# A change to a kernel

A Trainium2 kernel in Tile for eight cores. Each change is traced through the code before it is run; then its result is given, and at the end why.

## The inputs

From the reference program:

~~~python
kernel_name = 'mk_seq_postln_d1_jaxref_r8_56b916'
_drawn_inputs = setup_float32
def setup_float32(seed: int=0):
    np.random.seed(seed)
    _w = jnp.asarray
    def _L0_attn_setup():
        import jax, jax.numpy as jnp
        import numpy as np
        D_MODEL = 256
        N_QUERY = 4
        N_HEAD = 8
        D_HEAD = D_MODEL // (N_QUERY * N_HEAD)
        D_KV = D_HEAD * N_HEAD
        BATCH, SEQ = (2, 256)
        key = jax.random.key(0)
        ks = jax.random.split(key, 5)
        w_scale = 1.0 / np.sqrt(D_MODEL).astype(np.float32)
        x = jax.random.normal(ks[0], (BATCH, SEQ, D_MODEL), jnp.float32)
        Wq = jax.random.normal(ks[1], (D_MODEL, D_MODEL), jnp.float32) * w_scale
        Wk = jax.random.normal(ks[2], (D_KV, D_MODEL), jnp.float32) * w_scale
        Wv = jax.random.normal(ks[3], (D_KV, D_MODEL), jnp.float32) * w_scale
        memory = jax.random.normal(ks[4], (D_KV, D_KV), jnp.float32) * 0.02
        memory_norm = jnp.ones((D_KV, 1), jnp.float32)
        memory_weight = jnp.ones((1,), jnp.float32)
        return dict(x=x, Wq=Wq, Wk=Wk, Wv=Wv, memory=memory, memory_norm=memory_norm, memory_weight=memory_weight)
    _L0_attn_in = _L0_attn_setup()
    def _L0_ffn_setup():
        import jax, jax.numpy as jnp
        import numpy as np
        D_MODEL = 256
        D_EXPERT = 1024
        EPS = 1e-08
        def ternary_quant(w):
            scale = jnp.mean(jnp.abs(w)) + EPS
            q = jnp.clip(jnp.round(w / scale), -1.0, 1.0) * scale
            return w + jax.lax.stop_gradient(q - w)
        key = jax.random.key(0)
        k_x, k_up, k_gate, k_down = jax.random.split(key, 4)
        std_in = 1.0 / np.sqrt(D_MODEL)
        std_exp = 1.0 / np.sqrt(D_EXPERT)
        return {'x': jax.random.normal(k_x, (4, 256, D_MODEL), dtype=jnp.float32), 'W_up': jax.random.normal(k_up, (D_EXPERT, D_MODEL), dtype=jnp.float32) * std_in, 'W_gate': jax.random.normal(k_gate, (D_EXPERT, D_MODEL), dtype=jnp.float32) * std_in, 'W_down': jax.random.normal(k_down, (D_MODEL, D_EXPERT), dtype=jnp.float32) * std_exp}
    _L0_ffn_in = _L0_ffn_setup()
    _d = {'L0_attn_x': _L0_attn_in['x'], 'L0_attn_Wq': _L0_attn_in['Wq'], 'L0_attn_Wk': _L0_attn_in['Wk'], 'L0_attn_Wv': _L0_attn_in['Wv'], 'L0_attn_memory': _L0_attn_in['memory'], 'L0_attn_memory_norm': _L0_attn_in['memory_norm'], 'L0_attn_memory_weight': _L0_attn_in['memory_weight'], 'L0_ffn_W_up': _L0_ffn_in['W_up'], 'L0_ffn_W_gate': _L0_ffn_in['W_gate'], 'L0_ffn_W_down': _L0_ffn_in['W_down']}
    _x0 = _d['L0_attn_x']
    _d['L0_attn_x'] = jax.random.normal(jax.random.fold_in(jax.random.key(0), 1), (2, 1024, 256), dtype=_x0.dtype)
    del _x0
    return _d
def setup_float32(seed=0):
    import zlib
    import numpy as np
    out = dict(_drawn_inputs(seed))
    spreads = {'L0_attn_memory_norm': (1.0, 0.2)}
    factors = {}
    for name, (base, spread) in spreads.items():
        noise = np.random.default_rng([zlib.crc32(name.encode()), seed]).standard_normal(out[name].shape)
        drawn = base * np.exp(spread * noise) if base else spread * noise
        out[name] = jnp.asarray(drawn.astype(out[name].dtype))
    for name, factor in factors.items():
        out[name] = (out[name] * factor).astype(out[name].dtype)
    return out
def setup_inputs():
    return {k: jnp.asarray(v).astype(jnp.bfloat16) for k, v in setup_float32(0).items()}
~~~

## The kernel

This version passes the check below.

~~~python
import concourse.bass as bass
import concourse.tile as tile
from concourse import mybir
from concourse.libnrt import (
    PhysicalAddress,
    get_dma_mask_from_physical,
    logical_to_physical_core_id,
)
from concourse.masks import make_identity
FP32 = mybir.dt.float32
BF16 = mybir.dt.bfloat16
I32 = mybir.dt.int32
ALU = mybir.AluOpType
AF = mybir.ActivationFunctionType
AX = mybir.AxisListType
ENG = mybir.EngineType
NH, NQ, DH, D, T, E = 8, 4, 8, 256, 1024, 1024
SCALE = float(DH) ** -0.5
def input_shard_spec():
    return {"L0_attn_x": ("core_a", None, None)}
def compute(nc, tc, ins, yall, cp, wp, ppool, ps_o, ps_m):
    x = ins["L0_attn_x"]
    wq, wk, wv = ins["L0_attn_Wq"], ins["L0_attn_Wk"], ins["L0_attn_Wv"]
    mem, mnorm, mweight = ins["L0_attn_memory"], ins["L0_attn_memory_norm"], ins["L0_attn_memory_weight"]
    wup, wgate, wdown = ins["L0_ffn_W_up"], ins["L0_ffn_W_gate"], ins["L0_ffn_W_down"]
    V, S, P, G, SP = nc.vector, nc.scalar, nc.tensor, nc.gpsimd, nc.sync
    xs = cp.tile([128, 4, 2, D], BF16, name="xs")
    wqs = cp.tile([128, 2, D], BF16, name="wqs")
    wks = cp.tile([64, D], BF16, name="wks")
    wvs = cp.tile([64, D], BF16, name="wvs")
    mem2b = cp.tile([128, 2, 65], BF16, name="mem2b")
    mw = cp.tile([128, 1], BF16, name="mw")
    ident = cp.tile([128, 128], BF16, name="ident")
    wqp = cp.tile([128, 2, NQ, 2, 128], BF16, name="wqp")
    wkp = cp.tile([128, 2, 2, 128], BF16, name="wkp")
    va = cp.tile([128, 8, NH, DH + 1], BF16, name="va")
    ones = cp.tile([128, 128], FP32, name="ones")
    wut = cp.tile([128, 2, E], BF16, name="wut")
    wgt = cp.tile([128, 2, E], BF16, name="wgt")
    wdt = cp.tile([128, 8, D], BF16, name="wdt")
    S.dma_start(out=wqs[:], in_=wq[:, :].rearrange("(o p) d -> p o d", p=128))
    S.dma_start(out=wks[:], in_=wk[:, :])
    S.preload_act_table(AF.Exp)
    wz = cp.tile([128, 128], BF16, name="wz")
    V.memset(wz[:].bitcast(I32), 0)
    V.memset(wqp[:].bitcast(I32), 0)
    make_identity(nc, ident[:])
    G.memset(wkp[:], 0.0)
    G.dma_start(out=wvs[:], in_=wv[:, :])
    G.memset(va[:, :, :, DH : DH + 1], 1.0)
    G.memset(ones[:], 1.0)
    G.dma_start(out=mw[:], in_=mweight[None, :].to_broadcast([128, 1]))
    mem2 = cp.tile([128, 2, 65], FP32, name="mem2")
    G.memset(mem2b[:], 0.0)
    for o in range(2):
        G.dma_start(out=mem2b[o * 64 : o * 64 + 64, o, 0:64], in_=mem[:, :])
        G.dma_start(out=mem2b[o * 64 : o * 64 + 64, o, 64:65], in_=mnorm[:, :])
    G.tensor_copy(mem2[:], mem2b[:])
    j = SP.partition_id() & 3
    for c in range(4):
        off = ((j + c) & 3) * 256
        SP.dma_start(
            out=xs[:, c, :, :],
            in_=x[0, bass.ds(off, 256), :].rearrange("(t p) d -> p t d", p=128),
        )
    SP.dma_start_transpose(out=wut[:], in_=wup[:, :])
    SP.dma_start_transpose(out=wgt[:], in_=wgate[:, :])
    SP.dma_start_transpose(out=wdt[:], in_=wdown[:, :])
    wvt = cp.tile([128, 2, 64], BF16, name="wvt")
    xt = cp.tile([128, 8, 2, 128], BF16, name="xt")
    kp = cp.tile([128, 2, T], BF16, name="kp")
    qp = cp.tile([128, 2, 2, NQ, 128], BF16, name="qp")
    hpool = tc.tile_pool(name="ps_h", bufs=1, space=bass.MemoryType.PSUM)
    ps_h = hpool.__enter__()
    hb = [ps_h.tile([128, 512], FP32, name="hb%d" % n) for n in range(6)]
    ho = ps_o.tile([128, 512], FP32, name="ho", tag="o")
    wqT = [hb[n][:, 0:128].bitcast(BF16) for n in (0, 1)]
    xT = [hb[n][:, 0:128].bitcast(BF16).rearrange("p (dh t) -> p dh t", dh=2) for n in (2, 3)]
    q0 = [hb[n][:, 0:256] for n in (4, 5)]
    k0 = [hb[n][:, 128:256] for n in (0, 3)]
    wkT = ho[:, 0:64].bitcast(BF16).rearrange("p (dh q) -> p dh q", dh=2)
    hm = ps_m.tile([128, 512], FP32, name="m", tag="m")
    def warm_head(n):
        for _ in range(n):
            P.matmul(hm[:, 0:128], wz[:], wz[:], start=True, stop=True)
    warm_head(19)
    for dh in range(2):
        for o in range(2):
            P.transpose(
                wqT[dh][:, o * 128 : (o + 1) * 128], wqs[:, o, dh * 128 : (dh + 1) * 128], ident[:]
            )
    wqp_v = wqp[:].rearrange("p dh q g (r i) -> p dh (q g r) i", r=4)
    V.tensor_copy(wqp_v[:, 0, :, 0:8], wqT[0].rearrange("p (n i) -> p n i", i=8))
    S.copy(wqp_v[:, 1, :, 0:8], wqT[1].rearrange("p (n i) -> p n i", i=8))
    wqc = cp.tile([128, 2, D], BF16, name="wqc")
    G.tensor_copy(wqc[:].rearrange("p dh (n i) -> p dh n i", i=8), wqp_v[:, :, :, 0:8])
    for dh in range(2):
        P.transpose(wkT[:, dh, :], wks[:, dh * 128 : (dh + 1) * 128], ident[0:64, 0:64])
    V.tensor_copy(
        wkp[:].rearrange("p dh g (r i) -> p (dh g r) i", r=4)[:, :, 0:8],
        wkT.rearrange("p dh (n i) -> p (dh n) i", i=8),
    )
    warm_head(4)
    def x_transpose(dst, c, t):
        for dh in range(2):
            P.transpose(dst[:, dh, :], xs[:, c, t, dh * 128 : (dh + 1) * 128], ident[:])
    def k_proj(dst, g, lo, n):
        for dh in range(2):
            P.matmul(
                dst.rearrange("p (t s) -> p t s", t=n),
                wkp[:, dh, g, :],
                xt[:, lo : lo + n, dh, :],
                start=dh == 0,
                stop=dh == 1,
            )
    def q_proj(dst, g, b, qs=range(NQ)):
        for k, q in enumerate(qs):
            for dh in range(2):
                P.matmul(
                    dst[:, k * 128 : (k + 1) * 128],
                    wqp[:, dh, q, g, :],
                    xt[:, b, dh, :],
                    start=dh == 0,
                    stop=dh == 1,
                )
    def v_proj(dst, c):
        for t in range(2):
            for dh in range(2):
                P.matmul(
                    dst[:, t * 64 : (t + 1) * 64],
                    xt[:, c * 2 + t, dh, :],
                    wvt[:, dh, :],
                    start=dh == 0,
                    stop=dh == 1,
                )
    def v_evac(src, c):
        V.tensor_copy(
            va[:, 2 * c : 2 * c + 2, :, 0:8], src.rearrange("p (t h i) -> p t h i", t=2, h=NH)
        )
    x_transpose(xT[0], 0, 0)
    x_transpose(xT[1], 0, 1)
    S.copy(xt[:, 0], xT[0])
    V.tensor_copy(xt[:, 1], xT[1])
    warm_head(4)
    k_proj(k0[0], 0, 0, 1)
    q_proj(q0[0], 0, 0, (0, 1))
    V.tensor_copy(kp[:, 0, 0:128], k0[0])
    q_proj(q0[1], 0, 0, (2, 3))
    k_proj(k0[1], 0, 1, 1)
    V.tensor_copy(qp[:, 0, 0, 0:2, :], q0[0].rearrange("p (q s) -> p q s", q=2))
    S.copy(qp[:, 0, 0, 2:4, :], q0[1].rearrange("p (q s) -> p q s", q=2))
    V.tensor_copy(kp[:, 0, 128:256], k0[1])
    hpool.__exit__(None, None, None)
    order = [
        (t, h) for c in range(4) for g in range(2) for t in (2 * c, 2 * c + 1) for h in range(4 * g, 4 * g + 4)
    ]
    units = [(0, t, h) for t, h in order]
    units += [(1, t, h) for t in range(8) for h in range(4)]
    left = {4: 0, 5: 0, 6: 0, 7: 0}
    a, b = (4, 5, 7), (4, 5, 6)
    for hs in (a, b, a, b, (5, 6, 7), (4, 6, 7), a, b, a, (6, 7, 6), (7, 6)):
        for h in hs:
            units.append((1, left[h], h))
            left[h] += 1
    groups = [units[u : u + 3] for u in range(0, len(units), 3)]
    NG = len(groups)
    sc, pts, ops = {}, {}, {}
    spool = tc.tile_pool(name="ps_s", bufs=2, space=bass.MemoryType.PSUM, reuse_waits="tile")
    ps_s = spool.__enter__()
    def scores(i):
        sc[i] = ps_s.tile([128, 1536], FP32, name="sps", tag="s")
        for k, (b, t, h) in enumerate(groups[i]):
            g, r = h // 4, h % 4
            P.matmul(
                sc[i][:, k * 512 : (k + 1) * 512],
                kp[32 * r : 32 * r + 32, g, t * 128 : (t + 1) * 128],
                qp[32 * r : 32 * r + 32, g, b, :, :],
                start=True,
                stop=True,
            )
    def expo(i):
        n = len(groups[i]) * 512
        pts[i] = ppool.tile([128, 1536], BF16, name="pt")
        S.activation(pts[i][:, 0:n], sc[i][:, 0:n], AF.Exp, scale=SCALE)
    def pv(i, only=None):
        for k, (b, t, h) in enumerate(groups[i]):
            if only is not None and b != only:
                continue
            first = b not in ops
            if first:
                ops[b] = ps_o.tile([128, 512], FP32, name="ops", tag="o")
            for q in range(NQ):
                o = (h * NQ + q) * (DH + 1)
                P.matmul(
                    ops[b][:, o : o + DH + 1],
                    pts[i][:, k * 512 + q * 128 : k * 512 + (q + 1) * 128],
                    va[:, t, h, :],
                    start=first and q == 0,
                    stop=t == 7,
                    skip_group_check=True,
                )
    scores(0)
    m = ps_m.tile([128, 512], FP32, name="m", tag="m")
    k_proj(m[:, 0:256], 1, 0, 2)
    V.tensor_copy(kp[:, 1, 0:256], m[:, 0:256])
    scores(1)
    for n, pool in ((0, ps_o), (1, ps_m)):
        q1 = pool.tile([128, 512], FP32, name="q1", tag="o" if n == 0 else "m")
        q_proj(q1, 1, 0, (2 * n, 2 * n + 1))
        V.tensor_copy(
            qp[:, 1, 0, 2 * n : 2 * n + 2, :], q1[:, 0:256].rearrange("p (q s) -> p q s", q=2)
        )
    slots = {i: [] for i in range(NG)}
    def xchunk(c, vc, wv_too=False):
        mm = ps_m.tile([128, 512], FP32, name="m", tag="m")
        xTc = mm[:, 0:256].bitcast(BF16).rearrange("p (t dh s) -> p t dh s", t=2, dh=2)
        wvT = mm[:, 384:448].bitcast(BF16).rearrange("p (dh q) -> p dh q", dh=2)
        if vc is not None:
            v_proj(mm[:, 256:384], vc)
        if wv_too:
            for dh in range(2):
                P.transpose(wvT[:, dh, :], wvs[:, dh * 128 : (dh + 1) * 128], ident[0:64, 0:64])
        if c is not None:
            for t in range(2):
                x_transpose(xTc[:, t], c, t)
            V.tensor_copy(xt[:, 2 * c : 2 * c + 2], xTc)
        if wv_too:
            V.tensor_copy(wvt[:], wvT)
        if vc is not None:
            v_evac(mm[:, 256:384], vc)
    def kchunk(c, g, vc=None):
        mm = ps_m.tile([128, 512], FP32, name="m", tag="m")
        if vc is not None:
            v_proj(mm[:, 256:384], vc)
        k_proj(mm[:, 0:256], g, 2 * c, 2)
        if vc is not None:
            v_evac(mm[:, 256:384], vc)
        V.tensor_copy(kp[:, g, c * 256 : (c + 1) * 256], mm[:, 0:256])
    slots[0].append(lambda: xchunk(1, None, True))
    slots[1].append(lambda: kchunk(1, 0, 0))
    slots[2].append(lambda: kchunk(1, 1))
    slots[4].append(lambda: xchunk(2, 1))
    slots[5].append(lambda: kchunk(2, 0))
    slots[6].append(lambda: kchunk(2, 1))
    slots[8].append(lambda: xchunk(3, 2))
    slots[9].append(lambda: kchunk(3, 0))
    slots[10].append(lambda: kchunk(3, 1, 3))
    def qb(g):
        mm = ps_m.tile([128, 512], FP32, name="m", tag="m")
        q_proj(mm, g, 1)
        V.tensor_copy(qp[:, g, 1, :, :], mm[:].rearrange("p (q s) -> p q s", q=NQ))
    slots[12].append(lambda: qb(0))
    slots[14].append(lambda: qb(1))
    sg = cp.tile([128, 2, 256], FP32, name="sg")
    qe = cp.tile([128, 2, 256], FP32, name="qe")
    base = cp.tile([128, 2, D], FP32, name="base")
    wmix = cp.tile([128, 1], FP32, name="wmix")
    wcmp = cp.tile([128, 1], FP32, name="wcmp")
    held = {}
    def qc(o):
        if o == 0:
            held["qc"] = ps_m.tile([128, 512], FP32, name="m", tag="m")
        for dh in range(2):
            P.matmul(
                held["qc"][:, o * 256 : (o + 1) * 256].rearrange("p (t s) -> p t s", t=2),
                wqc[:, dh, o * 128 : (o + 1) * 128],
                xt[:, 0:2, dh, :],
                start=dh == 0,
                stop=dh == 1,
            )
    def elu():
        mm = held["qc"][:].rearrange("p (o s) -> p o s", o=2)
        th = cp.tile([128, 1], FP32, name="th")
        S.activation(th[:], mw[:], AF.Tanh, scale=0.5)
        S.activation(qe[:], mm, AF.Exp)
        V.tensor_scalar(wmix[:], th[:], 0.5, 0.5, ALU.mult, ALU.add)
        V.tensor_scalar(wcmp[:], th[:], -0.5, 0.5, ALU.mult, ALU.add)
        V.tensor_scalar(qe[:], qe[:], 1.0, -1.0, ALU.min, ALU.add)
        V.scalar_tensor_tensor(sg[:], mm, 0.0, qe[:], ALU.max, ALU.add)
    def amem_half(b, o):
        if o == 0:
            held["am"] = ps_m.tile([128, 512], FP32, name="m", tag="m")
        P.matmul(
            held["am"][:, o * 130 : (o + 1) * 130],
            sg[:, o, b * 128 : (b + 1) * 128],
            mem2[:].rearrange("p o f -> p (o f)"),
            start=True,
            stop=True,
        )
    def amem(b):
        amem_half(b, 1)
        av = held["am"][:, 0:260].rearrange("p (q f) -> p q f", q=NQ)
        rd = wp.tile([128, NQ], FP32, name="rd")
        V.reciprocal(rd[:], av[:, :, 64])
        V.tensor_scalar(rd[:], rd[:], wmix[:], None, ALU.mult)
        bv = base[:, b, :].rearrange("p (h q i) -> p q h i", h=NH, q=NQ)
        V.tensor_tensor(
            bv,
            av[:, :, 0:64].rearrange("p q (h i) -> p q h i", h=NH),
            rd[:].unsqueeze(2).unsqueeze(3).to_broadcast([128, NQ, NH, DH]),
            ALU.mult,
        )
        V.tensor_tensor(bv, bv, xs[:, 0, b, :].rearrange("p (q h i) -> p q h i", q=NQ, h=NH), ALU.add)
    slots[16].append(lambda: (qc(0), qc(1)))
    slots[18].append(elu)
    for b in range(2):
        slots[19 + 2 * b].append(lambda b=b: (amem_half(b, 0), amem(b)))
    red = cp.tile([128, 12], FP32, name="red")
    scl = cp.tile([128, 3], FP32, name="scl")
    thr = cp.tile([128, 3], FP32, name="thr")
    nthr = cp.tile([128, 3], FP32, name="nthr")
    hsu = cp.tile([128, 1], FP32, name="hsu")
    call = cp.tile([128, 1], FP32, name="call")
    sgd = cp.tile([128, 1], FP32, name="sgd")
    wts = (wut, wgt, wdt)
    tu = cp.tile([128, 2, E], BF16, name="tu")
    tg = cp.tile([128, 2, E], BF16, name="tg")
    td = cp.tile([128, 8, D], BF16, name="td")
    terns = (tu, tg, td)
    def flat(t):
        return t[:].rearrange("p a b -> p (a b)")
    def abs_piece(k, i):
        V.tensor_reduce(
            red[:, k * 4 + i : k * 4 + i + 1],
            flat(wts[k])[:, i * 512 : (i + 1) * 512],
            AX.X,
            ALU.add,
            apply_absolute_value=True,
        )
    for n, s0 in enumerate((3, 3, 4, 5, 6, 7, 7, 8, 9, 10, 11, 11)):
        slots[s0].append(lambda n=n: abs_piece(n // 4, n % 4))
    def scales():
        mm = ps_m.tile([128, 512], FP32, name="m", tag="m")
        P.matmul(mm[:, 0:12], ones[:], red[:], start=True, stop=True)
        V.tensor_reduce(scl[:], mm[:, 0:12].rearrange("p (k i) -> p k i", k=3), AX.X, ALU.add)
        V.tensor_scalar(scl[:], scl[:], 1.0 / (D * E), 1e-8, ALU.mult, ALU.add)
        V.tensor_scalar(thr[:], scl[:], 0.5, None, ALU.mult)
        V.tensor_scalar(nthr[:], scl[:], -0.5, None, ALU.mult)
        V.tensor_copy(hsu[:], thr[:, 0:1])
        V.tensor_tensor(sgd[:], scl[:, 1:2], scl[:, 2:3], ALU.mult)
        V.tensor_tensor(call[:], sgd[:], hsu[:], ALU.mult)
    def ternary(k, i):
        n = wts[k].shape[1] if k < 2 else 4
        if k < 2:
            w, o = wts[k][:, :, i * 512 : (i + 1) * 512], terns[k][:, :, i * 512 : (i + 1) * 512]
        else:
            w, o = wts[k][:, i * 4 : (i + 1) * 4, :], terns[k][:, i * 4 : (i + 1) * 4, :]
        neg = wp.tile([128, 1024], BF16, name="neg")
        nv = neg[:].rearrange("p (a b) -> p a b", a=n)
        V.tensor_scalar(nv, w, nthr[:, k : k + 1], None, ALU.is_lt)
        V.tensor_scalar(o, w, thr[:, k : k + 1], None, ALU.is_gt)
        V.tensor_tensor(o, o, nv, ALU.subtract)
    slots[15].append(scales)
    for s0, k, i in ((17, 0, 0), (20, 1, 0), (24, 0, 1), (26, 1, 1), (30, 2, 0), (32, 2, 1)):
        slots[s0].append(lambda k=k, i=i: ternary(k, i))
    eps = cp.tile([128, 1], FP32, name="eps")
    G.memset(eps[:], 1e-5)
    def sqrt_act(ag, tag):
        v = wp.tile([128, 1], FP32, name="v" + tag)
        S.activation(v[:], ag[:, 1:2], AF.Sqrt, bias=eps[:])
        return v
    def rstd(ag, r, tag, X=V):
        v = wp.tile([128, 1], FP32, name="v" + tag)
        w = wp.tile([128, 1], FP32, name="w" + tag)
        y0 = wp.tile([128, 1], FP32, name="ya" + tag)
        y1 = wp.tile([128, 1], FP32, name="yb" + tag)
        a0 = wp.tile([128, 1], FP32, name="aa" + tag)
        a1 = wp.tile([128, 1], FP32, name="ab" + tag)
        X.tensor_scalar(v[:], ag[:, 1:2], 1e-5, None, ALU.add)
        X.tensor_scalar(
            y0[:].bitcast(I32), v[:].bitcast(I32), -0.5, float(0x5F3759DF), ALU.mult, ALU.add
        )
        X.tensor_scalar(w[:], v[:], 0.0625, None, ALU.mult)
        X.tensor_scalar(a0[:], y0[:], v[:], y0[:], ALU.mult, ALU.mult)
        X.tensor_scalar(y1[:], a0[:], -3.0, y0[:], ALU.add, ALU.mult)
        X.tensor_scalar(a1[:], y1[:], w[:], y1[:], ALU.mult, ALU.mult)
        X.tensor_scalar(r, a1[:], -0.75, y1[:], ALU.add, ALU.mult)
    rec_all = cp.tile([128, 2, NQ * NH], FP32, name="rec_all")
    zs = cp.tile([128, 2, D], FP32, name="zs")
    ags = cp.tile([128, 2, 2], FP32, name="ags")
    rs = cp.tile([128, 2], FP32, name="rs")
    class Tail:
        def __init__(self, b, silu=False):
            self.t = {}
            self.silu = silu
            self.dps = None
            self.xr = None
            self.z, self.ag2, self.r2 = zs[:, b, :], ags[:, b, :], rs[:, b : b + 1]
            self.rec, self.base, self.y = rec_all[:, b, :], base[:, b, :], yall[:, b, :]
        def norm1_part(self, o, h0=0, h1=NH, st0=0):
            if self.xr is None:
                self.xr = wp.tile([128, D], FP32, name="xr")
                self.st = wp.tile([128, 18], FP32, name="sta")
                self.c = 0
            lo, hi, m = h0 * NQ, h1 * NQ, (h1 - h0) * NQ
            rec = self.rec[:, lo:hi]
            ov = o.rearrange("p (n e) -> p n e", e=DH + 1)[:, lo:hi, :]
            xr = self.xr[:, lo * DH : hi * DH]
            V.reciprocal(rec, ov[:, :, DH])
            V.scalar_tensor_tensor(
                xr.rearrange("p (n i) -> p n i", i=DH),
                ov[:, :, 0:DH],
                wcmp[:],
                rec.unsqueeze(2).to_broadcast([128, m, DH]),
                ALU.mult,
                ALU.mult,
            )
            V.tensor_tensor(xr, xr, self.base[:, lo * DH : hi * DH], ALU.add)
            if st0 is not None:
                xs0 = self.xr[:, st0 * NQ * DH : hi * DH]
                V.bn_stats(self.st[:, 6 * self.c : 6 * self.c + 6], xs0)
                self.c += 1
        def norm1_apply(self, d):
            V.tensor_scalar(
                d.rearrange("p (q h i) -> p h q i", q=NQ, h=NH),
                self.xr[:].rearrange("p (h q i) -> p h q i", q=NQ, h=NH),
                self.ag[:, 0:1],
                self.r[:],
                ALU.subtract,
                ALU.mult,
            )
        def norm1_b(self):
            self.ag = wp.tile([128, 2], FP32, name="aga")
            self.r = wp.tile([128, 1], FP32, name="yca")
            V.bn_aggr(self.ag[:], self.st[:, 0 : 6 * self.c])
            if self.silu:
                v = sqrt_act(self.ag[:], "a")
                V.reciprocal(self.r[:], v[:])
            else:
                rstd(self.ag[:], self.r[:], "a")
            self.x1b = wp.tile([128, D], BF16, name="x1b")
            self.norm1_apply(self.x1b[:])
        def norm1_x(self):
            self.x1 = wp.tile([128, D], FP32, name="x1")
            self.norm1_apply(self.x1[:])
        def trans(self):
            tps = ps_m.tile([128, 512], FP32, name="m", tag="m")
            tv = tps[:, 0:128].bitcast(BF16)
            for dh in range(2):
                P.transpose(
                    tv[:, dh * 128 : (dh + 1) * 128], self.x1b[:, dh * 128 : (dh + 1) * 128], ident[:]
                )
            self.x1t = wp.tile([128, 2, 128], BF16, name="x1t")
            V.tensor_copy(self.x1t[:], tv.rearrange("p (a s) -> p a s", a=2))
            self.hid = wp.tile([128, 8, 128], BF16, name="hid")
            return tps
        def up(self, e0, n):
            f = ps_m.tile([128, 512], FP32, name="m", tag="m")
            u, g = f[:, 0 : n * 128], f[:, 256 : 256 + n * 128]
            self.up_part(tu, e0, n, u)
            self.up_part(tg, e0, n, g)
            self.t[e0] = (u, g)
        def up_part(self, w, e0, n, dst):
            for k in range(n):
                for dh in range(2):
                    P.matmul(
                        dst[:, k * 128 : (k + 1) * 128],
                        w[:, dh, (e0 + k) * 128 : (e0 + k + 1) * 128],
                        self.x1t[:, dh, :],
                        start=dh == 0,
                        stop=dh == 1,
                    )
        def act(self, e0, n=2):
            u, g = self.t[e0]
            t = wp.tile([128, 512], FP32, name="t", bufs=4)
            tv = t[:, 0 : n * 128]
            if self.silu:
                S.activation(tv, u, AF.Silu, scale=scl[:, 0:1])
            else:
                S.activation(tv, u, AF.Tanh, scale=hsu[:])
                V.scalar_tensor_tensor(tv, tv, 1.0, u, ALU.add, ALU.mult)
            V.tensor_tensor(
                self.hid[:, e0 : e0 + n, :].rearrange("p a s -> p (a s)"), tv, g, ALU.mult
            )
        def down(self, ks):
            if 0 in ks and self.dps is None:
                self.dps = ps_m.tile([128, 512], FP32, name="m", tag="m")
            for k in ks:
                P.matmul(
                    self.dps[:, 0:256], self.hid[:, k, :], td[:, k, :], start=k == 0, stop=k == 7
                )
        def norm2_stats(self):
            V.scalar_tensor_tensor(
                self.z, self.dps[:, 0:256], (sgd if self.silu else call)[:], self.x1[:], ALU.mult, ALU.add
            )
            self.st2 = wp.tile([128, 6], FP32, name="stb")
            V.bn_stats(self.st2[:], self.z)
        def norm2_apply(self, X=V):
            X.tensor_scalar(self.y, self.z, self.ag2[:, 0:1], self.r2, ALU.subtract, ALU.mult)
    ta, tb = Tail(0), Tail(1, silu=True)
    def warm(n):
        mm = ps_m.tile([128, 512], FP32, name="m", tag="m")
        for _ in range(n):
            P.matmul(mm[:], tu[:, 0, 0:128], tu[:, 0, 0:512], start=True, stop=True)
    slots[26].append(ta.trans)
    for n in range(4):
        slots[27 + 2 * n].append(lambda n=n: ta.up(2 * n, 2))
        slots[29 + 2 * n].insert(0, lambda n=n: ta.act(2 * n))
    for n in range(3):
        slots[36 + n].append(lambda n=n: ta.down(range(8)[3 * n : 3 * n + 3]))
    slots[38].append(ta.norm2_stats)
    slots[38].append(lambda: V.bn_aggr(ta.ag2, ta.st2[:]))
    def finish_a():
        rstd(ta.ag2, ta.r2, "c", G)
        ta.norm2_apply(G)
    slots[39].append(finish_a)
    ok = cp.tile([128, 2 * NQ * NH], FP32, name="ok")
    flags = cp.tile([1, 2], I32, name="flags")
    cnt = cp.tile([1, 2], FP32, name="cnt")
    def safe_rows(b):
        n = NQ * NH
        low = wp.tile([128, NQ * NH], FP32, name="low")
        o = ok[:, b * n : (b + 1) * n]
        G.tensor_scalar(low[:], rec_all[:, b, :], 1e20, None, ALU.is_le)
        G.tensor_scalar(o, rec_all[:, b, :], 1e-20, None, ALU.is_ge)
        G.tensor_tensor(o, o, low[:], ALU.mult)
        G.tensor_reduce(cnt[0:1, b : b + 1], o, AX.XYZWC, ALU.add)
        if b == 1:
            G.tensor_tensor(cnt[0:1, 1:2], cnt[0:1, 0:1], cnt[0:1, 1:2], ALU.add)
        G.tensor_copy(flags[0:1, b : b + 1], cnt[0:1, b : b + 1])
    yield
    for i in range(NG):
        expo(i)
        if i == NG - 3:
            pv(i - 1)
            pv(i)
        if i + 2 < NG:
            scores(i + 2)
        for f in slots[i]:
            f()
        if 2 <= i <= 16:
            pv(i - 2)
        if i == 22:
            pv(21, only=0)
            ta.norm1_part(ops[0][:, 0:288])
            ta.norm1_b()
            ta.norm1_x()
            safe_rows(0)
        elif 16 <= i < NG - 3:
            if i == 23:
                pv(21, only=1)
            pv(i - 1)
        if i == 36:
            tb.norm1_part(ops[1][:, 0:288], 0, 4)
        if i == NG - 3:
            tb.norm1_part(ops[1][:, 0:288], 4, 6, 4)
            yield nc.values_load(flags[0:1, 0:1], engines=(ENG.Pool,), min_val=0, max_val=4096)
        if i > NG - 3:
            pv(i)
    def recompute(ps_f):
        kf = cp.tile([8, NH, T], BF16, name="kf")
        qf = cp.tile([8, NH, 2, NQ * 128], BF16, name="qf")
        kv = kf[:].rearrange("p (g r) t -> p g r t", g=2)
        qv = qf[:].rearrange("p (g r) b s -> p g r b s", g=2)
        for r in range(4):
            rows = slice(32 * r, 32 * r + 8)
            SP.dma_start(out=kv[:, :, r, :], in_=kp[rows, :, :])
            SP.dma_start(out=qv[:, :, r, :, :], in_=qp[rows].rearrange("p g b q s -> p g b (q s)"))
        kfl = kf[:].rearrange("p h t -> p (h t)")
        qfl = qf[:].rearrange("p h b s -> p (h b s)")
        vfl = va[:].rearrange("p t h e -> p t (h e)")
        with tc.For_i(0, 2) as b:
            osb = cp.tile([128, NQ * NH * (DH + 1)], FP32, name="osb")
            with tc.For_i(0, NH) as h:
                for q in range(NQ):
                    sp = ps_f.tile([128, 1024], FP32, name="sp")
                    for n in range(2):
                        P.matmul(
                            sp[:, n * 512 : (n + 1) * 512],
                            qfl[:, bass.ds(h * 1024 + b * 512 + q * 128, 128)],
                            kfl[:, bass.ds(h * 1024 + n * 512, 512)],
                            start=True,
                            stop=True,
                        )
                    mx = wp.tile([128, 1], FP32, name="fmx")
                    V.tensor_reduce(mx[:], sp[:], AX.X, ALU.max)
                    V.tensor_scalar(mx[:], mx[:], -SCALE, None, ALU.mult)
                    pr = wp.tile([128, 1024], BF16, name="fpr")
                    S.activation(pr[:], sp[:], AF.Exp, scale=SCALE, bias=mx[:])
                    tp = ps_f.tile([128, 1024], BF16, name="tp")
                    for t in range(8):
                        ts = slice(t * 128, (t + 1) * 128)
                        P.transpose(tp[:, ts], pr[:, ts], ident[:])
                    pT = wp.tile([128, 1024], BF16, name="fpT")
                    V.tensor_copy(pT[:], tp[:])
                    po = ps_f.tile([128, 512], FP32, name="po")
                    for t in range(8):
                        P.matmul(
                            po[:, 0 : DH + 1],
                            pT[:, t * 128 : (t + 1) * 128],
                            vfl[:, t, bass.ds(h * (DH + 1), DH + 1)],
                            start=t == 0,
                            stop=t == 7,
                        )
                    V.tensor_copy(
                        osb[:, bass.ds(h * NQ * (DH + 1) + q * (DH + 1), DH + 1)], po[:, 0 : DH + 1]
                    )
            tl = Tail(0)
            tl.base = base[:].rearrange("p b d -> p (b d)")[:, bass.ds(b * D, D)]
            tl.y = yall[:].rearrange("p b d -> p (b d)")[:, bass.ds(b * D, D)]
            tl.z = zs[:].rearrange("p b d -> p (b d)")[:, bass.ds(b * D, D)]
            tl.ag2 = ags[:].rearrange("p b d -> p (b d)")[:, bass.ds(b * 2, 2)]
            tl.r2 = rs[:, bass.ds(b, 1)]
            tl.norm1_part(osb[:])
            tl.norm1_b()
            tl.norm1_x()
            tl.trans()
            for e0 in range(0, 8, 2):
                tl.up(e0, 2)
                tl.act(e0)
            tl.down(range(8))
            tl.norm2_stats()
            V.bn_aggr(tl.ag2, tl.st2[:])
            rstd(tl.ag2, tl.r2, "b")
            tl.norm2_apply()
        V.memset(tb.dps[:, 0:256], 0.0)
        V.tensor_copy(tb.x1[:], zs[:, 1, :])
    spool.__exit__(None, None, None)
    S.preload_act_table_set("sqrt_and_others")
    tb.norm1_part(ops[1][:, 0:288], 6, 8, 6)
    safe_rows(1)
    tb.norm1_b()
    S.preload_act_table_set("silu_and_others")
    warm(6)
    tpool = tc.tile_pool(name="ps_t", bufs=1, space=bass.MemoryType.PSUM, reuse_waits="tile")
    ps_t = tpool.__enter__()
    tb.trans()
    tb.norm1_x()
    tb.dps = ps_o.tile([128, 512], FP32, name="fo", tag="o")
    f = [ps_t.tile([128, 512], FP32, name="f%d" % n) for n in range(6)]
    for k, (e0, n) in enumerate(((0, 2), (2, 4), (6, 2))):
        tb.up_part(tu, e0, n, f[2 * k])
        if k == 1:
            tb.up_part(tg, 0, 2, f[1])
    tb.up_part(tg, 2, 4, f[3])
    tb.up_part(tg, 6, 2, f[5])
    for k, (e0, n) in enumerate(((0, 2), (2, 4), (6, 2))):
        tb.t[e0] = (f[2 * k][:, 0 : n * 128], f[2 * k + 1][:, 0 : n * 128])
        tb.act(e0, n)
        tb.down(range(e0, e0 + n))
    tpool.__exit__(None, None, None)
    nok = nc.values_load(flags[0:1, 1:2], min_val=0, max_val=8192)
    with tc.If(nok < 8192, preferred_fallthrough_block=False):
        with tc.tile_pool(name="ps_f", bufs=1, space=bass.MemoryType.PSUM) as ps_f:
            recompute(ps_f)
    S.preload_act_table_set("sqrt_and_others")
    tb.norm2_stats()
    V.bn_aggr(tb.ag2, tb.st2[:])
    V.reciprocal(tb.r2, sqrt_act(tb.ag2, "b")[:])
    tb.norm2_apply()
def kernel(tc, ins, outs):
    nc = tc.nc
    out = outs[0]
    with (
        tc.tile_pool(name="const", bufs=1) as cp,
        tc.tile_pool(name="work", bufs=2) as wp,
        tc.tile_pool(name="pp", bufs=5) as ppool,
        tc.tile_pool(name="ps_o", bufs=1, space=bass.MemoryType.PSUM) as ps_o,
        tc.tile_pool(name="ps_m", bufs=1, space=bass.MemoryType.PSUM) as ps_m,
    ):
        recv = cp.tile([128, 2, 8, D], BF16, name="recv")
        yall = cp.tile([128, 2, D], BF16, name="yall")
        out_v = out[:, :, :].flatten_outer_dims().rearrange("(r b p) d -> p b r d", b=2, p=128)
        with (
            tc.manual_schedule(engines={ENG.PE, ENG.Activation, ENG.DVE, ENG.Pool, ENG.SP}),
        ):
            stages = compute(nc, tc, ins, yall, cp, wp, ppool, ps_o, ps_m)
            next(stages)
            with tc.collective(replica_groups=[list(range(8))], shared_outs=[recv[:]], sems=2) as cc:
                nok0 = next(stages)
                gather(tc, cc, 0, nok0, nc, out_v, recv, yall)
                for _ in stages:
                    pass
                gather(tc, cc, 1, nok0, nc, out_v, recv, yall)
def gather(tc, cc, b, nok0, nc, out_v, recv, yall):
    for arm in tc.SwitchCoreId([ENG.Pool, ENG.SP] + ([ENG.Activation] if b else [])):
        node = arm.pa.node_id
        rank = arm.logical % 8
        root = logical_to_physical_core_id(arm.logical - rank, node, trn_type="TRN2")
        if rank == 0:
            if b == 0:
                cc.wait_entry_barrier(synchronizes=[recv[:]])
            else:
                for bb in (1, 0):
                    nc.scalar.dma_start(out=out_v[:, bb, 0, :], in_=yall[:, bb, :])
            total = 0
            for rr in range(1, 8):
                src = logical_to_physical_core_id(arm.logical + rr, node, trn_type="TRN2")
                total += bin(get_dma_mask_from_physical(src, root)).count("1")
            cc.wait_inc(cc.sems[b], total, acquire=[recv[:, b]])
            nc.sync.dma_start(out=out_v[:, b, 1:8, :], in_=recv[:, b, 1:8, :])
        else:
            me = arm.pa.phys
            pa = PhysicalAddress.from_phys(root, node_id=node)
            def send(bb):
                cc.remote_dma(
                    recv[:, bb, rank, :],
                    yall[:, bb, :],
                    remote_sem=cc.sems[bb],
                    pid=pa.pnc,
                    routing_id=pa.rid,
                    dma_engine_mask=get_dma_mask_from_physical(me, root),
                )
            if b == 0:
                with tc.If(nok0 >= 4096):
                    send(0)
                cc.rebase()
            else:
                send(1)
                with tc.If(nok0 < 4096):
                    send(0)
~~~

## The check

Each version is built for the chip and then run in the instruction-level simulator with its race detector on. The run must end, and the outputs must be finite and agree with the reference within bounds. A version can fail by a data race, a semaphore race, a deadlock, NaN or inf, wrong values, a read of memory that it has not written, or a refusal by the build. The simulator fills memory that was never written with NaN and refuses most reads of bytes that still belong to an earlier tile. Tile gives a tile its slot at its first write; tiles of one tag take their slots in the order in which the code first writes them, while other ready work may be reordered; a deadlock over slots is found when the kernel is built. The race detector takes semaphore waits and drains, with what follows from them, as order. Queue order serves between TensorE's matmuls and transposes, except in the row-tile case below; on another engine it does not order a compute instruction's write after an earlier compute instruction's read, whatever the distance. It also counts as data races, when nothing orders them, two engines on one PSUM bank and 32-partition quadrant, reads included; two matmuls from different row tiles of one tiling mode into one bank and quadrant; and two Pool instructions in which different Q7 cores both read or both write the same 16 partitions, the cores being counted from each operand's start partition. A wait on an engine's compute instruction covers its earlier compute instructions. Most reads of SBUF or PSUM bytes last written under another tensor's name are refused, padding included.

## Change 1, to the kernel above

~~~diff
--- before.py
+++ after.py
@@ -301,10 +301,10 @@
             ALU.mult,
         )
         V.tensor_tensor(bv, bv, xs[:, 0, b, :].rearrange("p (q h i) -> p q h i", q=NQ, h=NH), ALU.add)
-    slots[16].append(lambda: (qc(0), qc(1)))
-    slots[18].append(elu)
+    slots[15].append(lambda: (qc(0), qc(1)))
+    slots[17].append(elu)
     for b in range(2):
-        slots[19 + 2 * b].append(lambda b=b: (amem_half(b, 0), amem(b)))
+        slots[18 + 2 * b].append(lambda b=b: (amem_half(b, 0), amem(b)))
     red = cp.tile([128, 12], FP32, name="red")
     scl = cp.tile([128, 3], FP32, name="scl")
     thr = cp.tile([128, 3], FP32, name="thr")
@@ -350,8 +350,8 @@
         V.tensor_scalar(nv, w, nthr[:, k : k + 1], None, ALU.is_lt)
         V.tensor_scalar(o, w, thr[:, k : k + 1], None, ALU.is_gt)
         V.tensor_tensor(o, o, nv, ALU.subtract)
-    slots[15].append(scales)
-    for s0, k, i in ((17, 0, 0), (20, 1, 0), (24, 0, 1), (26, 1, 1), (30, 2, 0), (32, 2, 1)):
+    slots[16].append(scales)
+    for s0, k, i in ((17, 0, 0), (19, 1, 0), (25, 0, 1), (27, 1, 1), (29, 2, 0), (31, 2, 1)):
         slots[s0].append(lambda k=k, i=i: ternary(k, i))
     eps = cp.tile([128, 1], FP32, name="eps")
     G.memset(eps[:], 1e-5)
@@ -492,32 +492,32 @@
         mm = ps_m.tile([128, 512], FP32, name="m", tag="m")
         for _ in range(n):
             P.matmul(mm[:], tu[:, 0, 0:128], tu[:, 0, 0:512], start=True, stop=True)
-    slots[26].append(ta.trans)
+    slots[25].insert(0, ta.trans)
     for n in range(4):
-        slots[27 + 2 * n].append(lambda n=n: ta.up(2 * n, 2))
-        slots[29 + 2 * n].insert(0, lambda n=n: ta.act(2 * n))
+        slots[26 + 2 * n].append(lambda n=n: ta.up(2 * n, 2))
+        slots[28 + 2 * n].insert(0, lambda n=n: ta.act(2 * n))
     for n in range(3):
-        slots[36 + n].append(lambda n=n: ta.down(range(8)[3 * n : 3 * n + 3]))
-    slots[38].append(ta.norm2_stats)
-    slots[38].append(lambda: V.bn_aggr(ta.ag2, ta.st2[:]))
+        slots[35 + n].append(lambda n=n: ta.down(range(8)[3 * n : 3 * n + 3]))
+    slots[37].append(ta.norm2_stats)
+    slots[37].append(lambda: V.bn_aggr(ta.ag2, ta.st2[:]))
     def finish_a():
         rstd(ta.ag2, ta.r2, "c", G)
         ta.norm2_apply(G)
-    slots[39].append(finish_a)
+    slots[38].append(finish_a)
     ok = cp.tile([128, 2 * NQ * NH], FP32, name="ok")
     flags = cp.tile([1, 2], I32, name="flags")
-    cnt = cp.tile([1, 2], FP32, name="cnt")
-    def safe_rows(b):
+    cnt = cp.tile([1, 1], FP32, name="cnt")
+    def safe_rows(b, X):
         n = NQ * NH
         low = wp.tile([128, NQ * NH], FP32, name="low")
         o = ok[:, b * n : (b + 1) * n]
-        G.tensor_scalar(low[:], rec_all[:, b, :], 1e20, None, ALU.is_le)
-        G.tensor_scalar(o, rec_all[:, b, :], 1e-20, None, ALU.is_ge)
-        G.tensor_tensor(o, o, low[:], ALU.mult)
-        G.tensor_reduce(cnt[0:1, b : b + 1], o, AX.XYZWC, ALU.add)
-        if b == 1:
-            G.tensor_tensor(cnt[0:1, 1:2], cnt[0:1, 0:1], cnt[0:1, 1:2], ALU.add)
-        G.tensor_copy(flags[0:1, b : b + 1], cnt[0:1, b : b + 1])
+        X.tensor_scalar(low[:], rec_all[:, b, :], 1e20, None, ALU.is_le)
+        X.tensor_scalar(o, rec_all[:, b, :], 1e-20, None, ALU.is_ge)
+        X.tensor_tensor(o, o, low[:], ALU.mult)
+    def count0():
+        safe_rows(0, G)
+        G.tensor_reduce(cnt[:], ok[:, 0 : NQ * NH], AX.XYZWC, ALU.add)
+        G.tensor_copy(flags[0:1, 0:1], cnt[:])
     yield
     for i in range(NG):
         expo(i)
@@ -535,7 +535,7 @@
             ta.norm1_part(ops[0][:, 0:288])
             ta.norm1_b()
             ta.norm1_x()
-            safe_rows(0)
+            count0()
         elif 16 <= i < NG - 3:
             if i == 23:
                 pv(21, only=1)
@@ -618,26 +618,31 @@
     spool.__exit__(None, None, None)
     S.preload_act_table_set("sqrt_and_others")
     tb.norm1_part(ops[1][:, 0:288], 6, 8, 6)
-    safe_rows(1)
     tb.norm1_b()
     S.preload_act_table_set("silu_and_others")
-    warm(6)
+    warm(5)
     tpool = tc.tile_pool(name="ps_t", bufs=1, space=bass.MemoryType.PSUM, reuse_waits="tile")
     ps_t = tpool.__enter__()
     tb.trans()
     tb.norm1_x()
+    safe_rows(1, V)
     tb.dps = ps_o.tile([128, 512], FP32, name="fo", tag="o")
     f = [ps_t.tile([128, 512], FP32, name="f%d" % n) for n in range(6)]
     for k, (e0, n) in enumerate(((0, 2), (2, 4), (6, 2))):
         tb.up_part(tu, e0, n, f[2 * k])
         if k == 1:
             tb.up_part(tg, 0, 2, f[1])
+            ns = ps_m.tile([128, 512], FP32, name="m", tag="m")
+            P.matmul(ns[0:1, 0:64], ones[:, 0:1], ok[:], start=True, stop=True)
     tb.up_part(tg, 2, 4, f[3])
     tb.up_part(tg, 6, 2, f[5])
     for k, (e0, n) in enumerate(((0, 2), (2, 4), (6, 2))):
         tb.t[e0] = (f[2 * k][:, 0 : n * 128], f[2 * k + 1][:, 0 : n * 128])
         tb.act(e0, n)
         tb.down(range(e0, e0 + n))
+        if k == 0:
+            with nc.allow_low_precision(reason="integer counts, exact"):
+                V.tensor_reduce(flags[0:1, 1:2], ns[0:1, 0:64], AX.X, ALU.add)
     tpool.__exit__(None, None, None)
     nok = nc.values_load(flags[0:1, 1:2], min_val=0, max_val=8192)
     with tc.If(nok < 8192, preferred_fallthrough_block=False):
~~~

### Trace

1. The diff, hunk by hunk.
- Hunk 1: `qc` moves from slot 16 to 15, `elu` from 18 to 17, `amem` from 19/21 to 18/20. Touches `ps_m` tag "m", `qe`, `sg`, `wmix`, `wcmp`, `base`.
- Hunk 2: `scales` moves from slot 15 to 16; ternary pieces move to 17, 19, 25, 27, 29, 31. Touches tag "m", `scl`, `thr`, `tu`, `tg`, `td`.
- Hunk 3: `ta.trans` goes to the front of slot 25; `up`, `act`, `down`, `norm2_stats` and `finish_a` come one slot earlier. `cnt` shrinks to [1,1]; `safe_rows` takes an engine; `count0` is new.
- Hunk 4: `count0()` replaces `safe_rows(0)` at i == 22.
- Hunk 5: `warm(5)`; `safe_rows(1, V)` after `norm1_x`; a new "m" tile `ns` with a matmul over `ok`; a VectorE reduce into `flags[0:1, 1:2]`.

2. Loop size. `units` has 64 + 32 + (10 × 3 + 2) = 128 entries, so NG = 43 and NG − 3 = 40. Slots 0 to 42 exist, and every index in the diff lies inside. Each trip i issues `expo(i)`, `scores(i + 2)`, the functions of slot i, then the `pv` calls. This closes on the ranges.

3. Tag "m" has one slot: `ps_m` is opened with `bufs=1`. A new "m" tile takes the slot at its first write, and only after every access to the previous "m" tile is done. First writes follow code order. All five engines are named in `tc.manual_schedule(engines={ENG.PE, ENG.Activation, ENG.DVE, ENG.Pool, ENG.SP})`, so the order on each of them is the order of the code. The passing code is arranged accordingly: `ta.act` is put in with `insert(0, ...)` so that the old `f` tile is read before `up` in the same slot writes the next.

4. Slots 14 to 18 by hand, old arrangement.
- Slot 14: `qb(1)` writes its tile and VectorE copies it out.
- Slot 15: `scales` matmul, then its VectorE `tensor_reduce` releases the tile.
- Slot 16: `qc(0)`, `qc(1)` write `held["qc"]`.
- Slot 17: `ternary(0, 0)`, no PSUM.
- Slot 18: `elu` reads `held["qc"]` for the last time.
- Slot 19: `am`.

No "m" tile is first written between 16 and 18.

5. The same slots after the change.
- Slot 15: `qc` writes `held["qc"]` (tile Q).
- Slot 16: `scales` calls `ps_m.tile(... tag="m")` (tile S) and issues `P.matmul(mm[:, 0:12], ones[:], red[:], ...)`.
- Slot 17: `elu`, then `ternary(0, 0)`.

Tile Q is read in slot 17 by `S.activation(qe[:], mm, AF.Exp)` and `V.scalar_tensor_tensor(sg[:], mm, 0.0, qe[:], ...)`. Does the S matmul wait on an instruction that is queued behind a user of S?

6. Following that question. The S matmul needs Q's only slot, so it waits for the `scalar_tensor_tensor` of `elu` on VectorE. In VectorE's queue, slot 16 comes first: `V.tensor_reduce(scl[:], mm[:, 0:12]...)` reads S and waits for the S matmul. The `scalar_tensor_tensor` of slot 17 stands behind that reduce. The Trainium skill gives VectorE a strict FIFO queue, so it cannot pass. The cycle is: PE matmul of `scales` → VectorE `scalar_tensor_tensor` of `elu` → (queue) VectorE `tensor_reduce` of `scales` → PE matmul of `scales`.

7. Could something break the cycle? A second slot would, but `bufs=1` is unchanged. A different tag would, but both tiles use `tag="m"`. Letting VectorE run `elu` ahead of `scales` would, as nothing in `elu`'s data depends on `scales`; but DVE is in the manually ordered set. Issuing the S write ahead of Q would need code order reversed, and slot 15 runs before slot 16. The cycle stays, on every core alike.

8. The other moves in hunks 1 and 2. `amem(0)` in slot 18 writes its tile after `elu` and reads it in the same slot; `amem(1)` in slot 20 likewise. `base` is complete at slot 20, before `ta.norm1_part` at i == 22. `red` column 11 is written in slot 11, before `scales`. `thr` is written in slot 16, before `ternary(0, 0)` in slot 17. These close.

9. The shifted `ta` chain. `x1b` comes at i == 22 and `trans` at 25. `up(0)`, `up(2)`, `up(4)`, `up(6)` fall in slots 26, 28, 30, 32, and the acts in 28, 30, 32, 34, each ahead of the next `up`. Columns 512 and up of `tu` and `tg` are produced in slots 25 and 27, before `up(4)` in slot 30. `td` comes in slots 29 and 31, before `down` in 35. `dps` is held from 35 to 37 with no other "m" tile inside; `norm2_stats` ends it in 37 and `finish_a` follows in 38. No second cycle here.

10. The new count. Who writes `ok[:, 0:64]` before the `ns` matmul? GpSimd fills 0:32 in `count0`, and VectorE fills 32:64 in `safe_rows(1, V)`, issued before the matmul. `ones` is the FP32 memset tile. The operands `ones[:, 0:1]` and `ok[:]` give a [1, 64] result over 128 partitions, matching `ns[0:1, 0:64]`. The row sums to at most 64 × 128 = 8192, matching `nok < 8192`.

11. `ns` as an "m" tile. It follows the `trans` tile, whose reader, the copy into `x1t`, is already queued on VectorE. Its reader is the later `tensor_reduce`, and no "m" tile is written between. That reduce takes one PSUM input and writes an I32 SBUF element inside `allow_low_precision`; `values_load` follows it. `cnt[:]` as a [1,1] output is fully written before `G.tensor_copy` reads it. Nothing fails here.

12. Weighing. The count rewrite and the `ta` shift hold up. The fault is the swap of `qc` and `scales`: one PSUM slot, with the older tile's last VectorE reader queued behind the newer tile's VectorE reader. It is met regardless of timing, and slot deadlocks are found at build, before any data could be wrong. The forecast is a deadlock reported when the kernel is built.

Verdict before the run: it deadlocks (chance of passing: 4 in 100).

### Result

The version deadlocked.

~~~text
concourse.bass_interp.DeadlockException: Deadlock detected!
Tile m_661 (needed by I-662, InstMatmult from kernel.py::334) is waiting for a slot of tag 'm' (without tag= or offset=, a tile's tag is its name) of pool 'ps_m' (bufs=1); all of that tag's slots are held by m_638.
If the tiles on a line above must be live at the same time, raise bufs= for their tag or give some of them another tag.
Core 0, ins I-663, InstTensorReduce from kernel.py::335 deadlocked waiting for instruction I-662, InstMatmult from kernel.py::334 to complete in instruction I-663
Core 0, ins I-664, InstTensorScalarPtr from kernel.py::336 deadlocked waiting for instruction I-663, InstTensorReduce from kernel.py::335 to complete in instruction I-664
Core 0, ins I-665, InstTensorScalarPtr from kernel.py::337 deadlocked waiting for instruction I-664, InstTensorScalarPtr from kernel.py::336 to complete in instruction I-665
Core 0, ins I-666, InstTensorScalarPtr from kernel.py::338 deadlocked waiting for instruction I-664, InstTensorScalarPtr from kernel.py::336 to complete in instruction I-666
Core 0, ins I-666, InstTensorScalarPtr from kernel.py::338 deadlocked waiting for instruction I-665, InstTensorScalarPtr from kernel.py::337 to start in instruction I-666
Core 0, ins I-667, InstTensorCopy from kernel.py::339 deadlocked waiting for instruction I-665, InstTensorScalarPtr from kernel.py::337 to complete in instruction I-667
Core 0, ins I-667, InstTensorCopy from kernel.py::339 deadlocked waiting for instruction I-666, InstTensorScalarPtr from kernel.py::338 to start in instruction I-667
Core 0, ins I-668, InstTensorTensor from kernel.py::340 deadlocked waiting for instruction I-664, InstTensorScalarPtr from kernel.py::336 to complete in instruction I-668
Core 0, ins I-668, InstTensorTensor from kernel.py::340 deadlocked waiting for instruction I-667, InstTensorCopy from kernel.py::339 to start in instruction I-668
Core 0, ins I-669, InstTensorTensor from kernels/ti
~~~

## Trying a fix

Steps 5 and 6 found it: m_661, first written by I-662 at line 334, is the tile of `scales`; m_638 is `held["qc"]`; I-663 is the reduce ahead of `elu`. The repair must end `scales` before `qc` writes, with `thr` ready for slot 17.

~~~diff
--- before.py
+++ after.py
@@ -351,5 +351,5 @@
         V.tensor_scalar(o, w, thr[:, k : k + 1], None, ALU.is_gt)
         V.tensor_tensor(o, o, nv, ALU.subtract)
-    slots[16].append(scales)
+    slots[15].insert(0, scales)
     for s0, k, i in ((17, 0, 0), (19, 1, 0), (25, 0, 1), (27, 1, 1), (29, 2, 0), (31, 2, 1)):
         slots[s0].append(lambda k=k, i=i: ternary(k, i))
~~~

In slot 15 `scales` now writes and reduces its tile before `qc` takes the slot, and no "m" tile is written until `elu` has read `held["qc"]` in slot 17. `red` is complete in slot 11, and `thr` precedes the first `ternary`. The earlier `ta` chain keeps every read ahead of the next tile. What remains at risk is the untried count: the one-row FP32 matmul and the VectorE reduce into I32. A pass is likely. Chance of passing: 88 in 100.

The patched version passed the check.

The run confirms that the ring is gone and that the rest of the change passes with it; the patched version was not run on a chip. It cures the fault and gives up the move of `scales` to slot 16. "The repair must end `scales` before `qc` writes" is too strong: by the code, `scales` could also stand in slot 17, after `elu` and before `ternary(0, 0)`, though no run tried that.

## Why change 1 failed

The rule is that a tag with one slot gives it to the next tile only after the last access to the tile before. On a manually ordered engine, that last access may therefore not be queued behind an instruction that needs the next tile. It comes from the code, the check's description and the message. Before the change, `scales` in 15 came ahead of `qc` in 16, and no "m" tile was first written between `qc` and `elu` in 18.

On a chip. The build stops while the instructions are being ordered, so no program exists and nothing reaches a chip.

The trace in hindsight. Steps 5 to 7 decided it, and they hold. The message confirms the tag, the pool, `bufs=1` and the waiting matmul of `scales`. Recounted: `units` is 64 + 32 + 32 = 128, giving 43 groups, and 64 columns by 128 partitions give 8192.

One detail of step 2 is false: at i == NG - 3 the `pv` calls come before `scores(i + 2)` and the functions of the slot. Nothing rests on it. In step 1 the first ternary piece does not move: it was in slot 17 before the change too. Step 9's chain and the count of steps 10 and 11 stand in the patched version, so its pass settles those doubts for the simulator.

To carry over. When work is moved between slots under a manual schedule, list the tiles of each `bufs=1` tag in order of first write and check that no access to one is queued behind an access to the next on the same engine, or waits for one through other engines.
